# A change to a kernel

A Trainium2 kernel in raw Bass. Each change is traced through the code before it is run; then its result is given, and at the end why.

## The inputs

From the reference program:

~~~python
kernel_name = 'mk_perceiver_d2_seqx_r4_6d7c9e'
~~~

The reference program's inputs, by name, type and shape:

~~~text
x: float32 [1, 128, 256]
ctx_1024: float32 [1, 12544, 256]
mask_BxSxS2_ff1: float32 [1, 128, 12544]
L0_xattn_Wq: float32 [256, 256]
L0_xattn_bq: float32 [256]
L0_xattn_Wk: float32 [256, 256]
L0_xattn_bk: float32 [256]
L0_xattn_Wv: float32 [256, 256]
L0_xattn_bv: float32 [256]
L0_attn_ln1_w: float32 [256]
L0_attn_ln1_b: float32 [256]
L0_attn_q_w: float32 [64, 256]
L0_attn_q_b: float32 [64]
L0_attn_k_w: float32 [64, 256]
L0_attn_k_b: float32 [64]
L0_attn_v_w: float32 [256, 256]
L0_attn_v_b: float32 [256]
L0_attn_o_w: float32 [256, 256]
L0_attn_o_b: float32 [256]
L0_attn_ln2_w: float32 [256]
L0_attn_ln2_b: float32 [256]
L0_attn_f1_w: float32 [1024, 256]
L0_attn_f1_b: float32 [1024]
L0_attn_f2_w: float32 [256, 1024]
L0_attn_f2_b: float32 [256]
L0_ffn_w_gate: float32 [1024, 256]
L0_ffn_w_up: float32 [1024, 256]
L0_ffn_w_down: float32 [256, 1024]
L1_xattn_Wq: float32 [256, 256]
L1_xattn_bq: float32 [256]
L1_xattn_Wk: float32 [256, 256]
L1_xattn_bk: float32 [256]
L1_xattn_Wv: float32 [256, 256]
L1_xattn_bv: float32 [256]
L1_xattn_Wo: float32 [256, 256]
L1_xattn_bo: float32 [256]
L1_attn_time_decay: float32 [256]
L1_attn_time_first: float32 [256]
L1_attn_time_mix: float32 [256]
L1_attn_combined_mix: float32 [256]
L1_attn_Wk: float32 [256, 256]
L1_attn_Wv: float32 [256, 256]
L1_attn_Wr: float32 [256, 256]
L1_attn_Wo: float32 [256, 256]
L1_ffn_w1: float32 [1024, 256]
L1_ffn_conv_w: float32 [1024, 1, 3]
L1_ffn_conv_b: float32 [1024]
L1_ffn_w2: float32 [256, 1024]
~~~

## The kernel

This version passes the check below. Parts that the changes do not touch are left out, as marked.

~~~python
from contextlib import ExitStack
import concourse.bass as bass
from concourse import mybir
ALU = mybir.AluOpType
ACT = mybir.ActivationFunctionType
F32 = mybir.dt.float32
BF16 = mybir.dt.bfloat16
AX_X = mybir.AxisListType.X
P = 128
D = 256
DC = D // P
H = 16
# ... lines 13 to 19 left out
NG = -(-NB // GT)
# ... lines 21 to 32 left out
def perceiver(nc, a, out):
    with ExitStack() as ctx:
        def sb(name, shape, dt=F32):
            return ctx.enter_context(nc.sbuf_tensor(name, shape, dt))
        signals = {}
        def sig(name):
            if name not in signals:
                signals[name] = ctx.enter_context(nc.semaphore(name))
            return signals[name]
        ps_scores = ctx.enter_context(nc.psum_tensor("ps_scores", [P, 4, 512], F32))
# ... lines 43 to 68 left out
        ones = sb("ones", [P, P])
# ... lines 70 to 111 left out
        w_sum, w_mean, w_scale = small[:, 56:61], small[:, 61:66], small[:, 66:71]
# ... lines 113 to 133 left out
        def tile0(m):
            return NB * (m // NG) + GT * (m % NG)
# ... lines 136 to 141 left out
        def keys0(m):
            return sum(key_units(k) for k in range(m))
        def values0(m):
            return sum(value_units(k) for k in range(m))
        def maxima_of(m):
            return H * halves(m)
        def maxima0(m):
            return sum(maxima_of(k) for k in range(m))
        def width(m):
            return min(HALF, P * size(m))
        def half_cols(m, half):
            return slice(HALF * half, HALF * half + width(m))
# ... lines 154 to 162 left out
        def tiles_to(s):
            m, first = block_of(s)
            return tile0(m) + (SPLIT if first else size(m))
        def ends_stage(m, t):
            return t == size(m) - 1 or is_split(m) and t == SPLIT - 1
        STAGES_OF = ((0, NG), (NG, BLOCKS + 2))
        CHAINS = {(NG, SPLIT - 2): NG + 1, (NG, 5): NG + 2, (NG + 1, 0): NG + 3}
        def chained(m, t):
            if (m, t) in CHAINS:
                return CHAINS[m, t]
            if m == NG or m % NG + 1 == NG:
                return None
            return stage(m + 1) if t == (CHAIN_AT if size(m + 1) == GT else LONE_FROM) else None
        def rowed(m, t):
            return stage(m, SPLIT) if is_split(m) and t == SPLIT - 1 else stage(m + 1) if t == ROWS_AT and m % NG + 1 < NG else None
        def lone(m, t):
            return m % NG == NG - 1 or m % NG == NG - 2 and t >= LONE_FROM
        def lone_at(m, t):
            return t - LONE_FROM if m % NG == NG - 2 else GT - LONE_FROM + t
        def spare(m, t):
            return lone(m, t) and lone_at(m, t) > 0
        def scores_in(m, t, half):
            if lone(m, t) and t % 2 and half == 0:
                return ps_max[:, :, :]
            return ps_scores[:, 2 * half:2 * half + 2, :]
        def pair_bank(i):
            return (ps_scores[:, 0:2, :], ps_scores[:, 2:4, :], ps_max[:, :, :])[i % 3]
        def max_of(m, j):
            if halves(m) == 1:
                return j // 8, 0, j // 4 % 2, j % 4
            c, half, zz, g = j // 16, j // 8 % 2, j // 4 % 2, j % 4
            return (half, c, zz, g) if is_split(m) else (c, half, zz, g)
# ... lines 195 to 203 stand in the diff
            if m == NG:
                own = ((2, 2, 2), (2, 2, 2), (2, 2, 0))[t] if t < SPLIT - 1 else own
                now = ((0, 0, 0), (0, 0, 0), (0, 0, 2), (2, 2, 2), (2, 2, 2), (2, 0, 2), (2, 2, 2), (2, 2, 2))[t]
            elif m == NG + 1:
# ... lines 208 to 214 stand in the diff
                now = (2, 0, 2 if t < CHAIN_AT else 0)
            if n + 2 < NG and m != NG:
                ahead = (0, 0, 2) if t == CHAIN_AT else (2, 0, 2) if t > CHAIN_AT else ahead
            return own, now, ahead
        MAXIMA, MAX_BANK, MAX_AFTER = {}, {}, {}
        TURN_BANK, TURN_AFTER, BEHIND_TURN = {}, {}, {}
        def turns_in(m, t):
            if sums_turned_in(m, t):
# ... lines 223 to 233 stand in the diff
                    MAXIMA[m, t] = []
                    for k in range(3):
                        if k == 1 and turns_in(m, t) and not lone(m, t):
                            TURN_BANK[m, t], TURN_AFTER[m, t] = turn_of, read[turn_of]
                            turned_here[turn_of] = turns_in(m, t)
                            turn_of = 1 - turn_of
                        here = []
                        for to, count in zip((m, m + 1, m + 2), counts):
                            at = done.get(to, 0)
                            upto = min(at + count[k], maxima_of(to)) if count[k] else at
# ... lines 244 to 251 stand in the diff
                            else:
                                MAX_BANK[to, j], MAX_AFTER[to, j] = turn_of, read[turn_of]
                                BEHIND_TURN[to, j] = turned_here.pop(turn_of, None)
                                read[turn_of] = maxima0(to) + j + 1
                                turn_of = 1 - turn_of
                        MAXIMA[m, t].append(here)
            assert all(done[m] == maxima_of(m) for m in range(NG * l, NG * (l + 1))), done
        KEYS_AT = {0: 0, 2: 1, 4: 2, 6: 3}
        VALUES_AT = {1: 0, 3: 1, 5: 2, 7: 3}
        def tiles_of(u):
            return slice(2 * u, 2 * u + 2)
        LATE_SUMS_AT, LATE_AT = (BLOCKS - 2, 3), (BLOCKS - 2, 5)
        BIAS_AT = 3
        def first_bank(u):
            return (ps_scores[:, 2, :], ps_scores[:, 3, :], ps_out)[u % 3]
        def turn_bank(m, t):
            return ps_proj[:, :] if lone(m, t) else ps_max[:, TURN_BANK[m, t], :]
        def max_bank(m, j):
            if m == 0:
                return (ps_max[:, j % 2, :], ps_scores[:, j % 2, :])[1 - j // 2 % 2]
            return (ps_max[:, 0, :], ps_max[:, 1, :], ps_proj)[MAX_BANK[m, j]]
        FIRST = [("k", 0, j, ("k_copied", j + 1)) for j in range(4)]
        FIRST += [("v", 0, u, ("v_copied", u + 1)) for u in range(4)]
        FIRST += [("k", 1, j, ("k_copied", 4 + j + 1)) for j in range(4)]
        FIRST_AT = ((2,), (3,), (4,), (5,), (6, 7), (8,), (9,), (10, 11))
        BETWEEN = [("k", NG + 1, 0), ("k", NG + 1, 1), ("v", NG, 0), ("v", NG, 1), ("v", NG, 2), ("k", NG + 1, 2), ("k", NG + 1, 3),
                   ("k", NG + 2, 0), ("v", NG, 3), ("v", NG + 1, 0), ("v", NG + 1, 1), ("v", NG + 1, 2), ("k", NG + 2, 1)]
        BESIDE = [("k", NG + 2, 2), ("k", NG + 2, 3), ("v", NG + 1, 3)]
        BESIDE_AT = (2, 5, 7)
        def keys_at(m, t):
# ... lines 282 to 292 left out
        def hidden_bank(half):
            return (ps_max[:, 0, :], ps_scores[:, 0, :])[half].bitcast(BF16)[:, 0:512]
# ... lines 295 to 300 left out
        def tap_bank(c):
            return (ps_scores[:, 0, 0:P], ps_scores[:, 1, 0:P], ps_max[:, 0, 0:P], ps_max[:, 1, 0:P])[c % 4]
# ... lines 303 to 305 left out
        def _(sp):
# ... lines 307 to 318 left out
            def load_first_ctx(half):
                at = slice(4 * half, 4 * (half + 1))
                sp.dma_start(ctx_t[0][:, at, :, :], a["ctx_t"][:, at]).then_inc(sig(f"first_ctx{half}"), 16)
            def load_mask_n(m):
                need("max_free", maxima0(m - 1))
                first = GT * m
                sp.dma_start(three(mask_n[m % 2], GT)[:, 0:size(m), :], a["mask_n"][:, first:first + size(m)]).then_inc(sig(f"mask_n_loaded{m % 2}"), 16)
            def load_mask_t(m):
                need("scores_biased", tile0(m - 1))
                need("bias_added", 2 * tile0(m - 1))
# ... lines 329 to 396 left out
        def _(pool):
# ... lines 398 to 422 left out
            def ternary(i):
                n, step, piece = i // (3 * PIECES), i // PIECES % 3, i % PIECES
                cols = slice(PIECE * piece, PIECE * (piece + 1))
# ... lines 426 to 432 left out
                elif step == 1:
# ... lines 434 to 437 left out
            def high(m, c):
                pool.wait_ge(sig("k_copied"), keys0(m) + halves(m) * (c + 1))
                need("max_ready", maxima0(m - 1))
                keys = slice(0, P * size(m))
                nc.gpsimd.tensor_copy(k_high[m % 2][:, c, keys], k_full[m % 3][:, c, keys]).then_inc(sig("k_high"), 1)
            def add_bias(m, t):
                T = tile0(m) + t
# ... lines 445 to 460 left out
            for half in range(2):
                cols = slice(HALF * half, HALF * (half + 1))
# ... lines 463 to 468 left out
            for m in range(BLOCKS):
# ... lines 470 to 474 left out
                for t in range(size(m)):
                    if l == 0 and not lone(m, t):
# ... lines 477 to 519 left out
        def _(act):
# ... lines 521 to 530 left out
            def root_table():
                act.wait_ge(sig("ones_set"), 1)
                nc.scalar.activation(stat[:, 30:31], ones[:, 0:1], ACT.Sqrt).then_inc(sig("table_loaded"), 1)
# ... lines 534 to 542 left out
            def abs_sum(n):
                act.wait_ge(sig(f"tern_loaded{n}"), 16)
                act.wait_ge(sig("abs_sums"), n)
                nc.scalar.activation(tern[n][:, :], w_stage(n), ACT.Abs, accum_out=w_sum[:, n:n + 1]).then_inc(sig("abs_sums"), 1)
            def keys_out(m, j, bank=ps_proj):
                act.wait_ge(sig("k_ready"), keys0(m) + j + 1)
                if j == 0 and m > 2:
                    act.wait_ge(sig("scores_ready"), 2 * tile0(m - 2))
# ... lines 551 to 554 left out
            def values_out(m, u, bank=ps_proj):
                act.wait_ge(sig("v_ready"), values0(m) + u + 1)
                at = tiles_of(u)
                if m > 1:
                    act.wait_ge(sig("pv_done"), tile0(m - 2) + min(at.stop, size(m - 2)))
# ... lines 560 to 574 left out
            def copy_second(T):
                act.wait_ge(sig("scores_ready"), 2 * T + 2)
                need("pv_done", T - 1)
                for k in range(2):
                    nc.scalar.copy(prob(T, 1)[:, 512 * k:512 * (k + 1)], ps_scores[:, 2 + k, :]).then_inc(sig("scores_copied"), 1)
            def exp_in_place(m, t, half):
                T = tile0(m) + t
                if lone(m, t):
                    act.wait_ge(sig("last_biased"), 2 * lone_at(m, t) + 2 - half)
                else:
                    act.wait_ge(sig(("scores_biased", "bias_added")[half]), (T + 1, 2 * T + 2)[half])
                nc.scalar.activation(prob(T, half), prob(T, half), ACT.Exp).then_inc(sig(f"exp_done{half}"), 1)
            def exp_scores(m, t, half):
                T = tile0(m) + t
# ... lines 589 to 594 left out
            def lent_out(m, t):
                if m >= NG:
                    stage_sums(m, t)
                if rowed(m, t):
                    rows_out(rowed(m, t), turn_bank(m, t))
# ... lines 600 to 608 left out
            for l in range(2):
# ... lines 610 to 637 left out
                for n in range(NG):
                    m = NG * l + n
                    for t in range(size(m)):
                        T = tile0(m) + t
                        if l == 0 and lone(m, t):
# ... lines 643 to 647 left out
                        elif l == 0:
# ... lines 649 to 656 left out
                        else:
                            exp_scores(m, t, int(lone(m, t)))
                            exp_scores(m, t, 1 - int(lone(m, t)))
                            lent_out(m, t)
                            projected(m, t)
                        if rowed(m, t):
                            max_out(rowed(m, t))
                sums_out(STAGES_OF[l][1] - 1)
                if l == 0:
# ... lines 666 to 682 left out
                    for c in range(FC):
                        act.wait_ge(sig("f1_ready"), 4 * (c // 4) + 4)
                        nc.scalar.activation(three(gelu, FC)[:, c, :], ps_scores[:, c // 4, 128 * (c % 4):128 * (c % 4) + 128],
# ... lines 686 to 690 left out
                    nc.scalar.activation(stat[:, 30:31], ones[:, 0:1], ACT.Silu).then_inc(sig("table_loaded"), 1)
# ... lines 692 to 694 left out
                    for half in range(2):
                        act.wait_ge(sig("gate_ready"), half + 1)
                        act.wait_ge(sig("scales_made"), 2)
                        nc.scalar.activation(gelu[:, 512 * half:512 * (half + 1)], ps_scores[:, half, :], ACT.Silu,
# ... lines 699 to 712 left out
            nc.scalar.activation(num, ps_scores[:, 2, 0:D], ACT.Exp, scale=-1.0).then_inc(sig("r_exp"), 1)
# ... lines 714 to 718 left out
            nc.scalar.activation(stat[:, 30:31], ones[:, 0:1], ACT.Silu).then_inc(sig("table_loaded"), 1)
# ... lines 720 to 739 left out
        def _(dve):
# ... lines 741 to 765 left out
            def scaled(k, w, b):
                dve.wait_ge(sig("turned"), k)
                v.tensor_scalar(xn_t[:, 0, :], ps_scores[:, 3, 0:P], w[:, 0:1] if w is not None else 1.0, b[:, 0:1], ALU.mult, ALU.add).then_inc(sig("first_scaled"), 1)
# ... lines 769 to 790 left out
            def quant_halves(src, dst, w, at, arrived, name):
# ... lines 792 to 798 left out
                for half in range(2):
                    cols = slice(512 * half, 512 * (half + 1))
# ... lines 801 to 805 left out
            def maximum(m, j):
                c, half, zz, g = max_of(m, j)
                h, J = 8 * c + 2 * g + zz, maxima0(m) + j
                if j == 0:
                    need("max_chain", 2 * stage(m))
                dve.wait_ge(sig("max_ready"), J + 1)
                if m < NG:
                    if j == 0:
                        dve.wait_ge(sig(f"mask_n_loaded{m % 2}"), m // 2 * 16 + 16)
                    need("max_free", J - 1)
                    ins = v.tensor_tensor_reduce(unread[:, j % 2, 0:width(m)], max_bank(m, j)[:, 0:width(m)], mask_n[m % 2][:, half_cols(m, half)],
                                                 1.0, -3e38, ALU.add, ALU.max, tile_max[:, h, half:half + 1])
                else:
                    ins = v.tensor_reduce(tile_max[:, h, half:half + 1], max_bank(m, j)[:, 0:width(m)], AX_X, ALU.max)
                ins.then_inc(sig("max_free"), 1)
            def pair_maximum(m, i):
# ... lines 822 to 824 left out
                dve.wait_ge(sig("max_ready"), maxima0(m) + 2 * i + 2)
                v.tensor_reduce(tile_max[:, :, half].rearrange("p (c g z) -> p c g z", c=DC, z=2)[:, c, g:g + 2, zz],
                                pair_bank(i)[:, :, 0:HALF], AX_X, ALU.max).then_inc(sig("max_free"), 2)
            def chain(m):
# ... lines 829 to 831 left out
                dve.wait_ge(sig("max_free"), maxima0(of) + (H if one else 2 * H))
# ... lines 833 to 845 left out
            def weight_scales(sums, cols, ready):
                dve.wait_ge(sig(ready), 1)
                out_(v.tensor_scalar(w_mean[:, cols], sums, 1.0 / (FF * D), 1e-5, ALU.mult, ALU.max), "w_read", 1 + cols.start // 3)
                link(v.reciprocal(w_scale[:, cols], w_mean[:, cols]))
                out_(v.tensor_copy(w_inv[:, cols], w_mean[:, cols]), "w_scaled", 1 + cols.start // 3)
            def late_sums():
                for n in (3, 4):
                    dve.wait_ge(sig(f"tern_loaded{n}"), 16)
                    v.tensor_reduce(w_sum[:, n:n + 1], w_stage(n), AX_X, ALU.add, apply_absolute_value=True).then_inc(sig("late_sums"), 1)
# ... lines 855 to 864 left out
            def bias_first(m, t):
                T = tile0(m) + t
# ... lines 867 to 870 left out
                v.tensor_tensor(prob(T, 0).rearrange("p (h q) -> p h q", h=8),
                                ps_scores[:, 0:2, :].rearrange("p a (h q) -> p (a h) q", q=P),
                                three(mask_t[m % 2], GT)[:, t, :].unsqueeze(1).to_broadcast([P, 8, P]),
                                ALU.add).then_inc(sig("scores_biased"), 1)
            def bias_last(m, t):
                T = tile0(m) + t
                dve.wait_ge(sig("bias_t"), 2 * m + 1 + (t >= 4))
                need("pv_done", T - 1)
                for half in (1, 0):
                    dve.wait_ge(sig("scores_ready"), 2 * T + 1 + half)
                    v.tensor_tensor(prob(T, half).rearrange("p (h q) -> p h q", h=8),
                                    scores_in(m, t, half).rearrange("p a (h q) -> p (a h) q", q=P),
                                    three(mask_t[m % 2], GT)[:, t, :].unsqueeze(1).to_broadcast([P, 8, P]),
                                    ALU.add).then_inc(sig("last_biased"), 1)
            out_(v.memset(ones[:, :], 1.0), "ones_set")
            link(v.memset(minus16[:, :], -1.0))
            link(v.memset(ln_eps, LN_EPS))
            link(v.memset(mask_shift, -1 / MASK_SCALE))
            link(v.memset(ln_eps2, LN_EPS * LN_EPS))
            dve.wait_ge(sig("x_loaded"), 16)
            hd = lambda t: t.rearrange("p (h d) -> p h d", h=H)
            for l in range(2):
                x_in = xs[l]
                ln(5 * l, x_in[:, :], xn[:, :], ("xn_ready", l + 1))
                link(v.memset(qz, 0.0))
                dve.wait_ge(sig(("q_bias0", "q_bias_scaled")[l]), (16, 1)[l])
                dve.wait_ge(sig("q_ready"), l + 1)
                if l == 0:
                    link(v.tensor_tensor(qf, ps_proj[:, 0:D], bq[l][:, :], ALU.add))
                qz5 = qz.rearrange("p (y e z d) -> p y e z d", y=2, z=2, d=HD)
                for zz in range(2):
                    def of_half(x):
                        return x.rearrange("p (e z d) -> p e z d", z=2, d=HD)[:, :, zz, :]
                    if l == 0:
                        ins = v.tensor_scalar(qz5[:, zz, :, zz, :], of_half(qf), HD ** -0.5, None, ALU.mult)
                    else:
                        ins = v.scalar_tensor_tensor(out=qz5[:, zz, :, zz, :], in0=of_half(ps_proj[:, 0:D]), scalar=HD ** -0.5,
                                                     in1=of_half(bq[1][:, :]), op0=ALU.mult, op1=ALU.add)
                    ins.then_inc(sig("qz_ready"), 1)
                dve.wait_ge(sig("wide_filled"), 2)
                v.memset(acc[:, :, :], 0.0)
                link(v.memset(run_max(NG * l - 1), -1e30))
                if l == 0:
                    for j in range(2 * H):
                        maximum(0, j)
                else:
# ... lines 917 to 922 stand in the diff
                        behind_scores, behind_weighing, ahead = MAXIMA[m, t]
                        early = before_mask(m, t, len(behind_scores))
                        for k, j in behind_scores[:early]:
                            maximum(k, j)
                        if l == 0 and lone(m, t):
                            bias_last(m, t)
                        elif l == 0:
                            bias_first(m, t)
                        if sums_turned_in(m, t):
                            add_sums(stage(m, t) - 1, turn_bank(m, t))
                        for k, j in behind_scores[early:]:
                            maximum(k, j)
                        if (m, t) == (BIAS_AT, 2):
                            dve.wait_ge(sig("consts"), 16 * 10)
                            dve.wait_ge(sig("vectors"), 16 * 5 * DC)
                            note(v.tensor_tensor(xs[0][:, :], xs[0][:, :], bv[:, :], ALU.add))
                            dve.wait_ge(sig("q_bias1"), 16)
                            v.tensor_scalar(bq[1][:, :], bq[1][:, :], HD ** -0.5, None, ALU.mult).then_inc(sig("q_bias_scaled"), 1)
                        if (m, t) == LATE_SUMS_AT:
                            late_sums()
                        if (m, t) == LATE_AT:
                            weight_scales(ps_proj[:, 0:2], slice(3, 5), "late_w_sums")
                            late_ternary(3)
                            late_ternary(4)
# ... lines 947 to 953 stand in the diff
                            maximum(k, j)
                add_sums(STAGES_OF[l][1] - 1)
                dve.wait_ge(sig("acc_added"), STAGES_OF[l][1])
                link(v.reciprocal(rden[:, :], acc[:, :, HD]))
                ins = v.tensor_tensor(hd(xn[:, :] if l else probs[:, 1, 0:D]), acc[:, :, 0:HD], rden[:, :].unsqueeze(2).to_broadcast([P, H, HD]), ALU.mult)
                if l == 1:
                    out_(ins, "ov_ready")
                else:
                    link(ins)
                if l == 0:
                    x1, x2 = xs[1][:, :], xs[0][:, :]
                    link(v.tensor_tensor(x1, probs[:, 1, 0:D], x_in[:, :], ALU.add))
                    link(v.bn_stats(stat[:, 0:6], x1))
                    v.bn_aggr(stat[:, 6:8], stat[:, 0:6]).then_inc(sig("ln_var"), 1)
                    dve.wait_ge(sig("ln_std"), 2)
                    link(v.reciprocal(stat[:, 32:33], stat[:, 31:32]))
                    out_(v.tensor_scalar(xn[:, :], x1, stat[:, 6:7], stat[:, 32:33], ALU.subtract, ALU.mult), "ln1_applied")
                    scaled(2, ln1_w, ln1_b)
                    dve.wait_ge(sig("ln_std"), 3)
                    link(v.reciprocal(stat[:, 10:11], stat[:, 9:10]))
                    link(v.tensor_scalar(a0, x1, stat[:, 6:7], stat[:, 10:11], ALU.subtract, ALU.mult))
                    dve.wait_ge(sig("mid_weights"), 16 * 9)
                    dve.wait_ge(sig("qkv_ready"), 1)
                    link(v.tensor_tensor(z[:, 0:P], ps_proj[:, 0:P], b_qkv[:, 0:P], ALU.add))
                    out_(v.tensor_scalar(feat_e, z[:, 0:P], 0.0, None, ALU.min), "feat_min")
                    v.memset(vone[:, D:D + 1], 1.0)
                    v.tensor_tensor(vone[:, 0:D], ps_proj[:, 2 * FEAT:QKV], b_qkv[:, 2 * FEAT:QKV], ALU.add).then_inc(sig("v_one"), 1)
                    dve.wait_ge(sig("feat_exp"), 1)
                    out_(v.scalar_tensor_tensor(out=feat, in0=z[:, 0:P], scalar=0.0, in1=feat_e, op0=ALU.max, op1=ALU.add), "feat_ready")
                    dve.wait_ge(sig("att_ready"), 1)
# ... lines 984 to 999 left out
                    def gated(half):
                        cols = slice(512 * half, 512 * (half + 1))
                        dve.wait_ge(sig("gate_ready"), 3 + half)
                        dve.wait_ge(sig("silu_ready"), 1 + half)
                        link(v.scalar_tensor_tensor(out=big[:, cols], in0=ps_scores[:, 2 + half, :], scalar=stat[:, 21:22],
# ... lines 1005 to 1026 left out
            for c in range(DC):
                now, before, after = r3[:, c, 1:P + 1], r3[:, c, 0:P], r3[:, c, 2:P + 2]
                if c == 0:
                    link(v.tensor_scalar(xm3[:, c, :], now, t_mix[:, c:c + 1], None, ALU.mult))
# ... lines 1031 to 1037 left out
            out_(v.tensor_scalar(kk, ps_scores[:, 0, 0:D], 60.0, None, ALU.min), "k_min")
# ... lines 1039 to 1055 left out
            vps = ps_scores[:, 1, 0:D].rearrange("p (c t) -> p c t", c=DC)
# ... lines 1057 to 1079 left out
            for half in range(2):
                dve.wait_ge(sig("w1_ready"), half + 1)
                v.tensor_tensor(hp[:, 4 * half:4 * half + 4, 1:P + 1], ps_scores[:, half, :].rearrange("p (c t) -> p c t", t=P),
# ... lines 1083 to 1094 left out
            quant_halves(lambda half: ps_scores[:, 2 + half, :], hq, 4, 26, turned_back, "sq_made")
# ... lines 1096 to 1099 left out
        def _(pe):
            mm, tr = nc.tensor.matmul, nc.tensor.transpose
# ... lines 1102 to 1108 left out
            def turn_apart(src):
                for c in range(DC):
                    last = tr((ps_scores[:, 3, 0:P], ps_max[:, 0, P:2 * P])[c], src[:, P * c:P * (c + 1)], ident[:, :])
                return last
            def project(dst, w, src=xn_t):
                for c in range(DC):
                    last = mm(dst, src[:, c, :], w[:, c, :], start=(c == 0), stop=(c == DC - 1))
# ... lines 1116 to 1118 left out
            def values_whole(m, u, bank):
# ... lines 1120 to 1123 left out
                for t in range(at.start, at.stop):
                    for c in range(DC):
                        last = mm(bank[:, D * (t - at.start):D * (t - at.start + 1)], ctx_t[m % 3][:, t, c, :], wv[l][:, c, :],
                                  start=(c == 0), stop=(c == DC - 1))
                last.then_inc(sig("v_ready"), 1)
            def keys_whole(m, j, bank):
# ... lines 1130 to 1133 left out
                for c in range(DC):
                    last = mm(bank[:, 0:HALF], wk[l][:, c, P * oc:P * (oc + 1)], ctx_t[m % 3][:, 4 * half:4 * half + 4, c, :],
                              start=(c == 0), stop=(c == DC - 1))
                last.then_inc(sig("k_ready"), 1)
            def values_in(m, u, bank=ps_proj):
# ... lines 1139 to 1143 left out
                for t in range(at.start, at.stop):
                    for c in range(DC):
                        for g in range(4):
                            keys = slice(32 * g, 32 * (g + 1))
                            last = mm(bank[32 * g:32 * (g + 1), D * (t - at.start):D * (t - at.start + 1)], ctx_t[m % 3][:, t, c, keys],
                                      wv[l][:, c, :], start=(c == 0), stop=(c == DC - 1))
                last.then_inc(sig("v_ready"), 1)
            def keys_in(m, j, bank=ps_proj):
# ... lines 1152 to 1156 left out
                elif j == 0:
                    ctx_ready(m)
                for c in range(DC):
                    for g in range(4):
                        dims = slice(P * oc + 32 * g, P * oc + 32 * (g + 1))
                        last = mm(bank[32 * g:32 * (g + 1), 0:width(m)], wk[l][:, c, dims], ctx_t[m % 3][:, 4 * half:min(4 * half + 4, size(m)), c, :],
                                  start=(c == 0), stop=(c == DC - 1))
                last.then_inc(sig("k_ready"), 1)
            def product(m, j, bank):
                c, half, zz, g = max_of(m, j)
                rows = slice(32 * g, 32 * (g + 1))
                mm(bank[:, 0:width(m)], q_high[rows, c, zz, :],
                   k_high[m % 2][rows, c, half_cols(m, half)], start=True, stop=True).then_inc(sig("max_ready"), 1)
            def maximum(m, j):
                J = maxima0(m) + j
                if m == 0 and j in (0, H // 2):
                    pe.wait_ge(sig("first_high"), 1 + j // (H // 2))
                elif j == 0 or max_of(m, j)[0] > max_of(m, j - 1)[0]:
                    pe.wait_ge(sig("k_high"), 2 * m + max_of(m, j)[0])
                if m == 0 and j == 2:
                    pe.wait_ge(sig("q_copied"), 2)
                if m == 0:
                    need("max_free", J - 3)
                elif MAX_BANK[m, j] == 2:
                    proj_free(("max_free", J + 1))
                else:
                    pe.wait_ge(sig("max_free"), MAX_AFTER[m, j])
                    if BEHIND_TURN[m, j]:
                        need(*BEHIND_TURN[m, j])
                product(m, j, max_bank(m, j))
            def pair_maximum(m, i):
                if i == 0:
                    pe.wait_ge(sig("k_high"), 2 * m + 1)
                if i == 2:
                    pe.wait_ge(sig("q_copied"), 4)
                need("max_free", maxima0(m) + 2 * (i - 2))
                for k in range(2):
                    product(m, 2 * i + k, pair_bank(i)[:, k, :])
            def scores(m, t):
                T = tile0(m) + t
                if in_stage(m, t) == 0:
# ... lines 1198 to 1205 stand in the diff
                    pe.wait_ge(sig("last_biased"), 2 * lone_at(m, t) - 1)
                elif m < NG:
                    need("scores_biased", T)
                    need("scores_copied", 2 * T)
                elif m > NG or t > 0:
                    pe.wait_ge(sig("exp_done0"), T - int(spare(m, t)))
                    pe.wait_ge(sig("exp_done1"), T)
                banks = [scores_in(m, t, g // 2)[:, g % 2, :] for g in range(4)]
                for g in range(4):
                    rows = slice(32 * g, 32 * (g + 1))
                    mm(banks[g], minus16[rows, :], max_rows[stage(m, t) % 2][rows, :], start=True, stop=True)
                for c in range(DC):
                    for g in range(4):
                        rows = slice(32 * g, 32 * (g + 1))
                        last = mm(banks[g][:, D * c:D * (c + 1)], k_full[m % 3][rows, c, P * t:P * (t + 1)],
                                  q_pad[rows, c, :], start=False, stop=True, skip_group_check=True)
                        if c == DC - 1 and g % 2 == 1:
                            last.then_inc(sig("scores_ready"), 1)
            def weigh(m, t):
                T = tile0(m) + t
                if t == 0:
                    pe.wait_ge(sig("v_copied"), values0(m + 1))
                    if m == 0:
                        pe.wait_ge(sig("k_copied"), 8)
                if in_stage(m, t) == 0:
                    need("sums_copied", stage(m, t))
                first = int(lone(m, t))
                for half in (first, 1 - first):
                    if half == first or m < NG or lone(m, t):
                        pe.wait_ge(sig(f"exp_done{half}"), T + 1)
                    for j, h in enumerate(HEADS[half]):
                        g, c, o = h % 4, h // 4, place(h)
                        last = mm(ps_out[VW * g:VW * (g + 1), P * c:P * (c + 1)], values[m % 2][:, t, h, :],
                                  prob(T, half)[:, P * o:P * (o + 1)], start=(in_stage(m, t) == 0 and half == first and j < 4), stop=ends_stage(m, t),
                                  skip_group_check=True)
                    if m < NG and lone(m, t) and half == first:
                        proj_free(None)
                        mm(ps_proj[0:32, 0:P], ident[:, 0:32], ident[:, :], start=True, stop=True)
                last.then_inc(sig("pv_done"), 1)
            def turn_sums(m, bank=ps_proj):
                pe.wait_ge(sig("sums_copied"), m + 1)
                for c in range(4):
                    last = tr(bank[:, P * c:P * (c + 1)], out_t[:, P * c:P * (c + 1)], ident[:, :])
                last.then_inc(sig("sums_turned"), 1)
            def sums_in_quarters(m, bank):
                pe.wait_ge(sig("sums_copied"), m + 1)
                for c in range(4):
                    for g in range(4):
                        rows = slice(32 * g, 32 * (g + 1))
                        last = mm(bank[rows, P * c:P * (c + 1)], out_t[:, P * c + 32 * g:P * c + 32 * (g + 1)], ident[:, :], start=True, stop=True)
                last.then_inc(sig("sums_turned"), 1)
            def max_in_quarters(m, bank):
                pe.wait_ge(sig("max_chain"), 2 * m + 2)
                for r in range(4):
                    for g in range(4):
                        rows = slice(32 * g, 32 * (g + 1))
                        last = mm(bank[rows, P * r:P * (r + 1)], max_wide[m % 2][:, r, g, :], ident16[:, :], start=True, stop=True)
                last.then_inc(sig("max_turned"), 1)
            def turns(m, t):
                if not turns_in(m, t):
                    return
                if lone(m, t):
                    proj_free(turns_in(m, t))
                else:
# ... lines 1270 to 1277 stand in the diff
                    last = tr(bank[:, :].bitcast(BF16)[:, P * r:P * (r + 1)], max_wide[m % 2][:, r, :, :].rearrange("p g w -> p (g w)"), ident16[:, :])
                last.then_inc(sig("max_turned"), 1)
            read_by = [None]
            def proj_free(then):
# ... lines 1282 to 1293 stand in the diff
                    proj_free(("k_copied", keys0(k) + j + 1))
                    keys_in(k, j)
                if values_at(m, t):
                    k, u = values_at(m, t)
                    proj_free(("v_copied", values0(k) + u + 1))
                    values_in(k, u)
            def between_read(u):
                what, m, j = BETWEEN[u]
                pe.wait_ge(sig("k_copied" if what == "k" else "v_copied"), (keys0(m) if what == "k" else values0(m)) + j + 1)
            def beside_read(u):
                what, m, j = BESIDE[u]
                pe.wait_ge(sig("k_copied" if what == "k" else "v_copied"), (keys0(m) if what == "k" else values0(m)) + j + 1)
            def beside_in(u):
                what, m, j = BESIDE[u]
                if u > 1:
                    beside_read(u - 2)
                (keys_in if what == "k" else values_in)(m, j, beside_bank(u))
            def between_in(*units):
                for u in units:
                    what, m, j = BETWEEN[u]
                    if u > 1:
                        between_read(u - 2)
                    (keys_whole if what == "k" else values_whole)(m, j, between_bank(u))
            def idle_products(n, bank=ps_out):
                for _ in range(n):
                    mm(bank[:, 0:D], ident[:, :], wq[0][:, 0, :], start=True, stop=True)
            def idents(n):
                for _ in range(n):
                    mm(ps_out[:, 0:P], ident[:, :], ident[:, :], start=True, stop=True)
            pe.wait_ge(sig("idents"), 3)
            idents(4)
            for l in range(2):
# ... lines 1326 to 1332 left out
                if l == 1:
                    idle_products(1, ps_scores[:, 1, :])
# ... lines 1335 to 1338 left out
                    between_read(11)
                    between_read(12)
                for zz in range(2):
                    for c in range(DC):
                        last = tr(ps_max[:, 1, P * (2 * c + zz):P * (2 * c + zz + 1)], qz[:, D * zz + P * c:D * zz + P * (c + 1)], ident[:, :])
                last.then_inc(sig("q_turned"), 1)
                if l == 0:
                    def first_in(u):
                        what, m, j, said = FIRST[u]
                        if u > 2:
                            pe.wait_ge(sig(FIRST[u - 3][3][0]), FIRST[u - 3][3][1])
                        (keys_in if what == "k" else values_in)(m, j, first_bank(u))
                    first_in(1)
                pe.wait_ge(sig("q_copied"), 2 * l + 1)
                if l == 0:
                    for j in range(2 * H):
                        maximum(0, j)
                        if j % 4 == 3:
                            for u in FIRST_AT[j // 4]:
                                first_in(u)
                else:
                    for i in range(H // 2):
                        pair_maximum(NG, i)
                        if i in BESIDE_AT:
                            beside_in(BESIDE_AT.index(i))
                    beside_read(1)
                read_by[0] = ("max_copied", NG * l + 1)
                if l == 1:
                    idle_products(1, ps_proj)
                turn_max(NG * l)
# ... lines 1369 to 1374 stand in the diff
                    for t in range(size(m)):
                        scores(m, t)
                        behind_scores, behind_weighing, ahead = MAXIMA[m, t]
                        for k, j in behind_scores:
                            maximum(k, j)
                        if t > 0:
                            weigh(m, t - 1)
                        elif n > 0:
                            weigh(m - 1, size(m - 1) - 1)
# ... lines 1384 to 1392 stand in the diff
                            mm(ps_proj[:, 0:2], ones[:, :], w_sum[:, 3:5], start=True, stop=True).then_inc(sig("late_w_sums"), 1)
                        projections(m, t)
                        if (m, t) == (NG, 0):
                            idle_products(1)
                        for k, j in ahead:
                            maximum(k, j)
                if l == 0:
                    proj_free(None)
                    idle_products(2, ps_proj)
                weigh(NG * l + NG - 1, size(NG - 1) - 1)
                proj_free(("acc_added", STAGES_OF[l][1]))
                if l == 1:
                    idle_products(1, ps_max[:, 1, :])
                turn_sums(STAGES_OF[l][1] - 1)
                if l == 1:
                    idle_products(1, ps_max[:, 1, :])
                if l == 0:
                    between_in(0, 1, 2)
                pe.wait_ge(sig("acc_added"), STAGES_OF[l][1])
                if l == 0:
                    pe.wait_ge(sig("mid_weights"), 16 * 9)
                    pe.wait_ge(sig("ln1_applied"), 1)
                    turn_apart(xn).then_inc(sig("turned"), 1)
                    pe.wait_ge(sig("turned_copied"), 2)
                    pe.wait_ge(sig("first_scaled"), 1)
                    project(ps_proj[:, 0:QKV], w_qkv).then_inc(sig("qkv_ready"), 1)
                    between_in(3)
                    pe.wait_ge(sig("feat_ready"), 1)
                    for n in range(2):
                        last = tr(ps_max[0:FEAT, 0, P * n:P * (n + 1)], feat[:, FEAT * n:FEAT * (n + 1)], ident[:, :])
                    last.then_inc(sig("feat_turned"), 1)
                    pe.wait_ge(sig("feat_t_ready"), 1)
                    mm(ps_proj[:, 0:P], feat_t[0:FEAT, P:2 * P], feat_t[0:FEAT, 0:P], start=True, stop=True).then_inc(sig("att_ready"), 1)
                    pe.wait_ge(sig("att_masked"), 1)
                    pe.wait_ge(sig("v_one"), 1)
                    mm(ps_proj[:, 0:D + 1], att, vone[:, 0:D + 1], start=True, stop=True).then_inc(sig("num_ready"), 1)
# ... lines 1429 to 1439 left out
                    for c in range(FC):
                        for k in range(DC):
                            last = mm(ps_scores[:, c // 4, P * (c % 4):P * (c % 4 + 1)], w_f1[:, k, P * c:P * (c + 1)], xn_t[:, k, :],
                                      start=(k == 0), stop=(k == DC - 1))
                        last.then_inc(sig("f1_ready"), 1)
                    for c in range(FC):
                        pe.wait_ge(sig("gelu_ready"), c + 1)
                        last = mm(ps_proj[:, 0:D], three(gelu, FC)[:, c, :], w_f2[:, c, :], start=(c == 0), stop=(c == FC - 1))
# ... lines 1448 to 1457 left out
                    for n in range(2):
                        for half in range(2):
                            for k in range(DC):
                                last = mm(ps_scores[:, 2 * n + half, :], xqt[:, P * k:P * (k + 1)],
# ... lines 1462 to 1471 left out
                    for c in range(FC):
                        pe.wait_ge(sig("hq_ready"), c // 4 + 1)
                        last = mm(ps_proj[:, 0:D], bigt.bitcast(BF16)[:, P * c:P * (c + 1)], tern[2][:, D * c:D * (c + 1)],
# ... lines 1475 to 1489 left out
            for n in (0, 2, 1):
                for o in range(DC):
                    for c in range(DC):
                        last = mm(ps_scores[:, n, P * o:P * (o + 1)], w_kvro[:, n, c, P * o:P * (o + 1)],
# ... lines 1494 to 1497 left out
            mm(ps_proj[:, 0:D], three(num)[:, 0, :], w_kvro[:, 3, 0, :], start=True, stop=False)
            pe.wait_ge(sig("wkv_ready"), 1)
            mm(ps_proj[:, 0:D], three(num)[:, 1, :], w_kvro[:, 3, 1, :], start=False, stop=True).then_inc(sig("rwkv_ready"), 1)
# ... lines 1501 to 1510 left out
            for c in range(FC):
                for k in range(DC):
                    last = mm(ps_scores[:, c // 4, P * (c % 4):P * (c % 4 + 1)], tern[3][:, FF * k + P * c:FF * k + P * (c + 1)],
# ... lines 1514 to 1519 left out
            for c in range(len(CONV_SPLIT), FC):
                for k in range(3):
                    last = mm(tap_bank(c), tap(c, k), hp[:, c, k:P + k], start=(k == 0), stop=(k == 2))
                last.then_inc(sig("pe_conv"), 1)
            for half in range(2):
                pe.wait_ge(sig(f"hs_ready{half}"), (1, FC // 2)[half])
                for c in range(4 * half, 4 * half + 4):
                    last = tr(ps_scores[:, 2 + half, P * (c - 4 * half):P * (c - 4 * half + 1)], hs[:, c, :], ident[:, :])
# ... lines 1528 to 1535 left out
            for c in range(FC):
                pe.wait_ge(sig("sq_ready"), c // 4 + 1)
                last = mm(ps_proj[:, 0:D], hqt[:, P * c:P * (c + 1)], tern[4][:, D * c:D * (c + 1)], start=(c == 0), stop=(c == FC - 1))
# ... lines 1539 to 1589 left out
~~~

## The check

Each version is built for the chip and then run in the instruction-level simulator with its race detector on. The run must end, and the outputs must be finite and agree with the reference within bounds. A version can fail by a data race, a semaphore race, a deadlock, NaN or inf, wrong values, a read of memory that it has not written, or a refusal by the build. The simulator fills memory that was never written with NaN and refuses most reads of bytes that still belong to an earlier tile.

## Change 1, to the kernel above

~~~diff
--- before.py
+++ after.py
@@ -195,9 +195,10 @@
         def sums_turned_in(m, t):
             return in_stage(m, t) == SUMS_AT and stage(m, t) > STAGES_OF[m // NG][0]
         def before_mask(m, t, count):
-            return count if m == 0 or m >= NG else min(count, 1)
+            return count if m >= NG or m == 0 and count_at(m, t)[1][1] else min(count, 1)
         SUMS_AT, WEIGHTS_AT = 1, 2
         CHAIN_AT, ROWS_AT = 6, 7
+        FIRST_AHEAD = 2
         def count_at(m, t):
             l, n = divmod(m, NG)
             own, now, ahead = (0, 0, 0), (0, 0, 0), (0, 0, 0)
@@ -208,7 +209,7 @@
                 own = (2, 0, 0) if t == 0 else own
                 now = ((0, 0, 2), (2, 0, 2), (2, 2, 2), (2, 2, 2), (2, 2, 2), (2, 0, 2), (2, 2, 0), (0, 0, 0))[t]
             elif m == 0:
-                now = (2, 2, 2) if t < 3 else (2, 0, 2) if t < CHAIN_AT else (2, 0, 0) if t == CHAIN_AT else now
+                now = (2, 2, 2) if 0 < t < 3 else (2, 0, 2) if t < CHAIN_AT else (2, 0, 0) if t == CHAIN_AT else now
             elif n + 1 < NG and size(m + 1) < GT:
                 now = ((2, 0, 2), (2, 0, 2), (2, 0, 0))[t] if t < 3 else now
             elif n + 1 < NG and t <= CHAIN_AT:
@@ -223,11 +224,18 @@
                 return "acc_added", stage(m, t)
             if rowed(m, t):
                 return "max_copied", rowed(m, t) + 1
+            if (m, t) == (0, WEIGHTS_AT):
+                return "w_read", 1
             return None
         for l in range(2):
             done = {NG * l: (2 * H, H)[l]}
             read = {bank: maxima0(NG * l) + (2 * H, H)[l] for bank in range(2)}
             turn_of, turned_here = 0, {}
+            if l == 0:
+                done[1] = FIRST_AHEAD
+                for j in range(FIRST_AHEAD):
+                    MAX_BANK[1, j], MAX_AFTER[1, j], BEHIND_TURN[1, j] = j, read[j], None
+                    read[j] = maxima0(1) + j + 1
             for m in range(NG * l, NG * (l + 1)):
                 for t in range(size(m)):
                     counts = count_at(m, t)
@@ -244,8 +252,8 @@
                             here += [(to, j) for j in range(at, upto)]
                             if count[k]:
                                 done[to] = upto
-                        swapped = k == 0 and len(here) == 2 and (m == 0 or m >= NG and sum(count[1] for count in counts) == 2)
-                        two = m > 0 and k == 0 and len(here) == 2 and not swapped
+                        swapped = k == 0 and len(here) == 2 and (m == 0 or m >= NG) and sum(count[1] for count in counts) == 2
+                        two = k == 0 and len(here) == 2 and not swapped
                         for i, (to, j) in enumerate(here):
                             if i == 0 and two or i == 1 and swapped:
                                 MAX_BANK[to, j] = 2
@@ -917,6 +925,9 @@
                     for i in range(H // 2):
                         pair_maximum(NG, i)
                 chain(NG * l)
+                if l == 0:
+                    for j in range(FIRST_AHEAD):
+                        maximum(1, j)
                 for n in range(NG):
                     m = NG * l + n
                     for t in range(size(m)):
@@ -947,7 +958,7 @@
                         for k, j in behind_weighing:
                             maximum(k, j)
                         if (m, t) == (0, WEIGHTS_AT):
-                            weight_scales(ps_scores[:, 0, 0:3], slice(0, 3), "w_sums")
+                            weight_scales(turn_bank(m, t)[:, 0:3], slice(0, 3), "w_sums")
                         if chained(m, t):
                             chain(chained(m, t))
                         for k, j in ahead:
@@ -1198,8 +1209,6 @@
                     pe.wait_ge(sig("max_copied"), stage(m, t) + 1)
                 if t == 0:
                     pe.wait_ge(sig("k_copied"), keys0(m) + key_units(m))
-                if (m, t - 1) == (0, WEIGHTS_AT):
-                    pe.wait_ge(sig("w_read"), 1)
                 if spare(m, t):
                     pe.wait_ge(sig("max_free"), maxima0(NG * (m // NG + 1)))
                 if m < NG and spare(m, t):
@@ -1270,8 +1279,11 @@
                     pe.wait_ge(sig("max_free"), TURN_AFTER[m, t])
                 if sums_turned_in(m, t):
                     sums_in_quarters(stage(m, t) - 1, turn_bank(m, t))
+                elif rowed(m, t):
+                    max_in_quarters(rowed(m, t), turn_bank(m, t))
                 else:
-                    max_in_quarters(rowed(m, t), turn_bank(m, t))
+                    pe.wait_ge(sig("abs_sums"), 3)
+                    mm(turn_bank(m, t)[:, 0:3], ones[:, :], w_sum[:, 0:3], start=True, stop=True).then_inc(sig("w_sums"), 1)
             def turn_max(m, bank=ps_proj):
                 pe.wait_ge(sig("max_chain"), 2 * m + 2)
                 for r in range(4):
@@ -1282,12 +1294,6 @@
                 if read_by[0]:
                     pe.wait_ge(sig(read_by[0][0]), read_by[0][1])
                 read_by[0] = then
-            def lent(m, t):
-                if m < NG and lone(m, t):
-                    pe.wait_ge(sig("last_biased"), 2 * lone_at(m, t) + 2)
-                else:
-                    pe.wait_ge(sig("scores_biased" if m < NG else "exp_done0"), tile0(m) + t + 1)
-                return ps_scores[:, 0, :]
             def projections(m, t):
                 if keys_at(m, t):
                     k, j = keys_at(m, t)
@@ -1369,6 +1375,8 @@
                 if l == 1:
                     beside_read(2)
                 if l == 0:
+                    for j in range(FIRST_AHEAD):
+                        maximum(1, j)
                     pe.wait_ge(sig("k_copied"), 7)
                 for n in range(NG):
                     m = NG * l + n
@@ -1384,9 +1392,6 @@
                         turns(m, t)
                         for k, j in behind_weighing:
                             maximum(k, j)
-                        if (m, t) == (0, WEIGHTS_AT):
-                            pe.wait_ge(sig("abs_sums"), 3)
-                            mm(lent(m, t)[:, 0:3], ones[:, :], w_sum[:, 0:3], start=True, stop=True).then_inc(sig("w_sums"), 1)
                         if (m, t) == LATE_AT:
                             proj_free(("w_scaled", 2))
                             pe.wait_ge(sig("late_sums"), 2)
~~~

### Trace

1. The diff, hunk by hunk.
   - `before_mask`: at m = 0 all of `behind_scores` precede the mask only where `count_at(m, t)[1][1]` is nonzero. `FIRST_AHEAD = 2` is new.
   - `count_at`: at m = 0, t = 0 goes from (2, 2, 2) to (2, 0, 2).
   - `turns_in`: (0, 2) now returns `"w_read", 1`. Planner: (1, 0) and (1, 1) are preassigned to `ps_max` banks 0 and 1.
   - `swapped`/`two`: block 0 takes `two` unless the middle count is 2.
   - DVE: two maxima of block 1 follow `chain(0)`; `weight_scales` reads `turn_bank(0, 2)` instead of `ps_scores` bank 0.
   - PE: `scores` loses its `w_read` wait. `turns` gains the weight-sum matmul behind `abs_sums` 3. `lent` is deleted. Two maxima follow `turn_max(0)`. The old matmul after `behind_weighing` is deleted.

2. Does the number of block 1 maxima still add up? Keys of block 1 have four units in `FIRST`, so `halves(1)` is 2 and there are 32 maxima. Ahead: 2. t = 0: 4. t = 1, 2: 6 each, 12. t = 3, 4, 5: 4 each, 12. t = 6: 2. The total is 32, so the assertion holds, and `chain(1)` at t = 6 follows the last one.

3. Are the two early maxima ordered on their banks? The last maxima of block 0, j = 30 and 31, use `ps_max` banks 0 and 1 (30 // 2 % 2 = 1). `MAX_AFTER` is 32 for both, so PE's `pe.wait_ge(sig("max_free"), MAX_AFTER[m, j])` covers those readers. PE and DVE both place the pair before tile 0, so `max_ready` is counted in the same order. On k_high, PE waits for 2 at m = 1. Pool's `high(1, 0)` needs `k_copied` 6, and `FIRST` has issued all eight key units by then. Where Pool calls `high` is left out, so no finding rests on it.

4. Does `two` at t = 0 collide in `ps_proj`? (1, 2) goes there; `read_by[0]` was set to `("max_copied", 1)`, so `proj_free` waits for ACT's copy of the turned maxima. It then holds `("max_free", 35)` for the next projection. DVE reads (1, 2) before `bias_first`, since early is 1. This closes.

5. Planner by hand. Start: read[0] = 33, read[1] = 34, turn_of = 0.
   - t = 0: (1, 2) in `ps_proj`; (1, 3) bank 0, after 33, read[0] = 36; (1, 4) bank 1, after 34, read[1] = 37; (1, 5) bank 0, after 36, read[0] = 38; turn_of = 1.
   - t = 1, no turn: (1, 6) bank 1, after 37, read[1] = 39; (1, 7) in `ps_proj`; (1, 8) bank 0, (1, 9) bank 1, (1, 10) bank 0, (1, 11) bank 1; read = {43, 44}, turn_of = 0.
   - t = 2, k = 0: (1, 12) bank 0, after 43, read[0] = 45; (1, 13) in `ps_proj`; turn_of = 1.
   - t = 2, k = 1: `turns_in(0, 2)` is true. `in_stage` is 2, not `SUMS_AT`; `rowed` needs t = 7; names up to block NG + 2 and the `lone` rule leave block 0 outside the lone blocks. So TURN_BANK = 1, TURN_AFTER = 44, `turned_here[1] = ("w_read", 1)`, turn_of = 0. Then (1, 14) takes bank 0, after 45; turn_of = 1. (1, 15) takes bank 1, after 44, and `BEHIND_TURN[1, 15]` becomes `("w_read", 1)`.

6. Is the new matmul itself safe? PE waits `max_free` 44, so (1, 11) has been read from bank 1. It writes 3 fp32 columns of that bank after `abs_sums` 3 and increments `w_sums`. Operands are `ones` [128, 128] and `w_sum[:, 0:3]`, the same as in the deleted matmul. ACT's `abs_sum` calls do not depend on this tile in the lines printed. PE reaches past the turn.

7. What does PE do next at (0, 2)? It runs `for k, j in behind_weighing: maximum(k, j)`. (1, 14) goes out to bank 0. For (1, 15) it waits `max_free` 44, then `if BEHIND_TURN[m, j]: need(*BEHIND_TURN[m, j])`, which is a wait for `w_read` to reach 1. Its `max_ready` increment, number 48 (maxima0(1) + 15 + 1), comes only after that.

8. Who gives `w_read` 1? In the printed code it comes from `weight_scales`, `out_(..., "w_read", 1 + cols.start // 3)`, called on DVE at (0, 2). DVE's order at that tile is `for k, j in behind_weighing: maximum(k, j)`, and only then `if (m, t) == (0, WEIGHTS_AT): weight_scales(turn_bank(m, t)[:, 0:3], ...)`. So DVE executes maximum(1, 14), then maximum(1, 15), whose first act is `dve.wait_ge(sig("max_ready"), J + 1)` with J = 47, i.e. 48.

9. Can either side slip past? DVE holds at 47 of 48 until PE issues (1, 15). PE holds at `w_read` 0 until DVE gets to `weight_scales`. DVE's instruction stream runs its own waits in program order, and so does PE's. The other `weight_scales`, at LATE_AT, is later on DVE. So the two waits close a cycle.

10. Do other turns have this shape? For summed turns DVE calls `add_sums(..., turn_bank(m, t))` before `behind_scores[early:]`, hence before `behind_weighing`, and `rowed` turns are read by ACT. Only the weight turn has its DVE reader behind the maxima that wait for it.

11. Did the old code have the cycle? There the sums went to `ps_scores` bank 0 after `behind_weighing` on PE, and on PE `w_read` was awaited only by `scores(0, 3)`. DVE could finish (1, 15) first. The new `BEHIND_TURN` entry is what moved the wait ahead.

12. Removed `w_read` wait in `scores`: `ps_scores` bank 0 no longer holds the sums, so nothing there is left unguarded.

13. Weighing: the bank rotation orders the memory accesses well, but PE waits for `w_read` before (1, 15) while DVE must read (1, 15) before it gives `w_read`. It depends on no timing and happens at tile 2 of block 0, before any output. The forecast is a deadlock.

Verdict before the run: it deadlocks (chance of passing: 3 in 100).

### Result

The version deadlocked.

~~~text
DeadlockException: Deadlock detected!
simulate(): machine quiescent with 43 timeline(s) still parked — deadlock:
  core 0 I-100: parked on SemWait { wait: SyncWait { sync_type: semaphore, id: 115, ant_name: Some("max_free"), wait_mode: sem_ge_imm, wait_value: Some(64), wait_reg: None }, receive_overhead_ns: 0 }
  core 0 I-1173: parked on SemWait { wait: SyncWait { sync_type: semaphore, id: 118, ant_name: Some("k_ready"), wait_mode: sem_ge_imm, wait_value: Some(10), wait_reg: None }, receive_overhead_ns: 8 }
  core 0 I-289: parked on SemWait { wait: SyncWait { sync_type: semaphore, id: 146, ant_name: Some("scores_copied"), wait_mode: sem_ge_imm, wait_value: Some(7), wait_reg: None }, receive_overhead_ns: 35 }
  core 0 I-3533: parked on SemWait { wait: SyncWait { sync_type: semaphore, id: 147, ant_name: Some("max_ready"), wait_mode: sem_ge_imm, wait_value: Some(48), wait_reg: None }, receive_overhead_ns: 11 }
  core 0 I-6740: parked on SemWait { wait: SyncWait { sync_type: semaphore, id: 216, ant_name: Some("w_read"), wait_mode: sem_ge_imm, wait_value: Some(1), wait_reg: None }, receive_overhead_ns: 29 }
[cut]
~~~

## Trying a fix

Steps 7 to 9 found it: PE is parked on `w_read` 1 inside `maximum(1, 15)`, DVE on `max_ready` 48 for that same maximum. DVE must call `weight_scales` before the `behind_weighing` loop, matching PE's order; dropping PE's wait would let bank 1 be overwritten unread.

~~~diff
--- before.py
+++ after.py
@@ -956,8 +956,8 @@
                             late_ternary(3)
                             late_ternary(4)
+                        if (m, t) == (0, WEIGHTS_AT):
+                            weight_scales(turn_bank(m, t)[:, 0:3], slice(0, 3), "w_sums")
                         for k, j in behind_weighing:
                             maximum(k, j)
-                        if (m, t) == (0, WEIGHTS_AT):
-                            weight_scales(turn_bank(m, t)[:, 0:3], slice(0, 3), "w_sums")
                         if chained(m, t):
                             chain(chained(m, t))
~~~

DVE now waits only for `w_sums` 1, which PE raises in `turns(0, 2)` ahead of both maxima, and then gives `w_read` 1, so (1, 15) can go out. The planner's banks and all counts stay unchanged. The new risk is that `abs_sums` 3 comes from ACT lines partly left out, which would matter if ACT needed one of these maxima first. A later fault hidden by the deadlock is possible but no printed line shows one. Chance of passing: 88 in 100.

The patched version passed the check.

The run confirms that the reordered DVE calls remove the cycle and that nothing behind it fails in the simulator; the patched version was not run on a chip. The patch cures the fault and keeps the change whole, the bank guard included. On DVE, `weight_scales` and its wait for `w_sums` now precede both `behind_weighing` maxima at (0, 2). The cycle asks for less than the "must" above: only (1, 15) waits on PE for `w_read`, so a call between (1, 14) and (1, 15) would break it too.

## Why change 1 failed

The rule comes from the code: each queue takes its waits in program order, so an engine must read a lent bank before it waits for the product that is held back until that read. Before the change the weight sums lay in `ps_scores` bank 0, and PE awaited their reader only in `scores(0, 3)`, behind both maxima.

A chip, not run, would hang too: the Trainium skill's page "Debugging Trainium Hangs" names an unsatisfiable set of semaphore waits as a cause of hangs.

The trace in hindsight. The forecast was right, and steps 7 to 9 decided it. The recounts in steps 2 and 5 hold: 32 maxima of block 1, and (1, 15) on bank 1 behind the weight turn. Step 3 leaves Pool's left-out calls of `high` open, and step 6 speaks of ACT only from printed lines; the patched version settles both for the simulator, since it keeps the early maxima and the turn.

To carry over. When a wait for a bank's reader moves ahead of a producer's instruction, check that the reader's engine reaches that read before any wait of its own that needs that instruction, or a later one in the producer's queue, directly or through another engine.
